# A change to a kernel

A Trainium2 kernel in raw Bass. Each change is traced through the code before it is run; then its result is given, and at the end why.

## The inputs

The reference program's inputs, by name, type and shape:

~~~text
x: float32 [32, 64, 128]
ctx_1024: float32 [32, 64, 128]
L0_xattn_W_Q: float32 [16, 128, 8]
L0_xattn_W_K: float32 [16, 128, 8]
L0_xattn_W_V: float32 [16, 128, 8]
L0_xattn_g_w: float32 [128, 128]
L0_xattn_g_b: float32 [128]
L0_xattn_out_w: float32 [128, 128]
L0_xattn_out_b: float32 [128]
L0_ffn_Wg: float32 [128, 8]
L0_ffn_bg: float32 [8]
L0_ffn_W1: float32 [8, 128, 512]
L0_ffn_b1: float32 [8, 512]
L0_ffn_W2: float32 [8, 512, 128]
L0_ffn_b2: float32 [8, 128]
~~~

## The kernel

This version passes the check below. Parts that the changes do not touch are left out, as marked.

~~~python
from contextlib import ExitStack
import numpy as np
import concourse.bass as bass
from concourse import mybir
F32 = mybir.dt.float32
BF16 = mybir.dt.bfloat16
F16 = mybir.dt.float16
I32 = mybir.dt.int32
ALU = mybir.AluOpType
ACT = mybir.ActivationFunctionType
AX = mybir.AxisListType
P = 128
BATCH, SEQ, D = 32, 64, 128
HEADS, HD = 16, 8
TOKENS = BATCH * SEQ
TILES = TOKENS // P
UNIT = 2 * P
UNITS = TOKENS // UNIT
UB = UNIT // SEQ
GROUPS = 4
GH = HEADS // GROUPS
Q = 32
QUARTER = TOKENS // 4
QT = TILES // 4
EXPERTS, HIDDEN = 8, 512
HC = HIDDEN // P
SLOT_TILES = TILES + EXPERTS - 1
ROW = 2 * D + 1
EPS = 1e-5
RING = 12
NO_TOKEN = 1 << 16
CONST_PARTS = [("ident", P), ("rotary", 4 * SEQ), ("causal", SEQ), ("head_in_group", GH),
# ... lines 33 to 39 left out
CONST_WIDTH = _at
EARLY_CONSTS = CONST_AT["head_mean"][0]
ATTN_WEIGHTS = ["q", "q_pair_swapped", "k", "k_pair_swapped", "v_transposed", "gate", "out"]
def build(nc, x, ctx, w_attn, g_b, out_b, w_gate, b_gate, w1, b1, w2, b2, consts, out):
    stack = ExitStack()
    with stack:
        def sb(name, shape, dt=F32):
            return stack.enter_context(nc.sbuf_tensor(name, shape, dt))
        def bank(name):
            return stack.enter_context(nc.psum_tensor(name, [P, 512], F32))
        def sem(name):
            return stack.enter_context(nc.semaphore(name))
        token_rows = nc.dram_tensor("token_rows", [TOKENS, ROW], F32, kind="Internal").ap()
        cst = sb("cst", [P, CONST_WIDTH])
        wat = sb("wat", [P, len(ATTN_WEIGHTS), P])
        w_v = sb("w_v", [P, P])
        warm = sb("warm", [P, 512], BF16)
        unused = sb("unused", [P, 4])
        gate_bias = sb("gate_bias", [P, 1])
        out_bias = sb("out_bias", [P, D])
        router_bias = sb("router_bias", [P, 1])
# ... lines 61 to 82 left out
        ret_sum = [sb(f"ret_sum{j}", [P, GH - 1, P]) for j in range(2)]
        retT = sb("retT", [P, TOKENS])
        gateT = sb("gateT", [P, TOKENS])
        ret_gate = sb("ret_gate", [P, TOKENS])
        squares = x_all[:, :, :].rearrange("p t d -> p (t d)")
        head_std = sb("head_std", [P, UNIT])
        head_rstd = sb("head_rstd", [P, UNIT])
        attn = [sb(f"attn{r}", [P, QUARTER]) for r in range(2)]
        rows = sb("rows", [P, TILES, 2 * D])
        stats2 = sb("stats2", [P, TILES, 6])
        mean_var2 = sb("mean_var2", [P, TILES, 2])
        var_eps2 = sb("var_eps2", [P, TILES])
        std2 = sb("std2", [P, TILES])
        rstd2 = sb("rstd2", [P, TILES])
        shift2 = sb("shift2", [P, TILES])
        xn2T = retT
        logitsT = sb("logitsT", [P, 512])
        te = [P, TILES, EXPERTS]
# ... lines 101 to 125 left out
        in_tile = sb("in_tile", [P, TILES, SLOT_TILES], F16)
        in_lane = sb("in_lane", [P, TILES, P], F16)
# ... lines 128 to 133 left out
        w1_now = [sb(f"w1_now{r}", [P, HIDDEN]) for r in range(2)]
        hiddenT = [sb(f"hiddenT{r}", [P, HC, P]) for r in range(2)]
        y_bias = [sb(f"y_bias{r}", [P, D]) for r in range(2)]
        bank_t, bank_q, bank_k, bank_gv = (bank(f"bank_{n}") for n in ("t", "q", "k", "gv"))
        bank_s = [bank(f"bank_s{i}") for i in range(2)]
        bank_o = [bank(f"bank_o{i}") for i in range(2)]
        def const(name, *dims):
            at, width = CONST_AT[name]
            part = cst[:, at:at + width]
            if dims:
                part = part.rearrange("p (a b) -> p a b", a=dims[0])
            return part
        consts_in, late_consts_in, attn_w_in, bias_in, expert_w_in = map(
            sem, ("consts_in", "late_consts_in", "attn_w_in", "bias_in", "expert_w_in"))
        x_in = [sem(f"x_in{c}") for c in range(4)]
        ctx_ld = [sem(f"ctx_ld{r}") for r in range(2)]
        zeroed, warm_zeroed = map(sem, ("zeroed", "warm_zeroed"))
        xb_done = sem("xb_done")
        dve_step = sem("dve_step")
        var_done, std_done, rstd_done = map(sem, ("var_done", "std_done", "rstd_done"))
        wv_done, wv_copied = map(sem, ("wv_done", "wv_copied"))
        xn_done, xT_done, xcT_done = map(sem, ("xn_done", "xT_done", "xcT_done"))
        q_done, k_done, gv_done = map(sem, ("q_done", "k_done", "gv_done"))
        q_rotated, k_rotated, q_summed, k_summed = map(sem, ("q_rotated", "k_rotated", "q_summed", "k_summed"))
        qh_done, kg_done, gv_copied = map(sem, ("qh_done", "kg_done", "gv_copied"))
        scores_done, sim_done, av_done = map(sem, ("scores_done", "sim_done", "av_done"))
        head0_done, head_added, ret_done = map(sem, ("head0_done", "head_added", "ret_done"))
        squared, ret_gated, hvar_done, hstd_done, hrstd_done = map(
            sem, ("squared", "ret_gated", "hvar_done", "hstd_done", "hrstd_done"))
        spread_done, attn_done, proj_done, x1_done = map(sem, ("spread_done", "attn_done", "proj_done", "x1_done"))
        var2_done, std2_done, rstd2_done, xn2_done, xn2T_done, xn2T_copied = map(
            sem, ("var2_done", "std2_done", "rstd2_done", "xn2_done", "xn2T_done", "xn2T_copied"))
# ... lines 166 to 177 left out
        START = 4 + 1
# ... lines 179 to 182 left out
        def _(sp):
            x_tiles = x.rearrange("(t p) d -> p t d", p=P)
            ctx_units = ctx.rearrange("(m j p) d -> m p j d", p=P, j=2)
            def load_ctx(m, r):
                sp.wait_ge(xT_done, START + m - 1)
                sp.dma_start(ctx_in[r][:, :, :],
                             ctx_units[m] if isinstance(m, int)
                             else ctx_units[bass.ds(m, 1)].rearrange("m p j d -> (m p) j d")
                             ).then_inc(ctx_ld[r], 16)
            for c in range(4):
                sp.dma_start(x_all[:, QT * c:QT * c + QT, :], x_tiles[:, QT * c:QT * c + QT, :]).then_inc(x_in[c], 16)
                if c == 0:
                    load_ctx(0, 0)
                    sp.dma_start(wat[:, :, :], w_attn).then_inc(attn_w_in, 16)
            load_ctx(1, 1)
            sp.dma_start(out_bias[:, :], out_b.partition_broadcast(P)).then_inc(bias_in, 16)
            sp.dma_start(router_bias[:, :], b_gate).then_inc(bias_in, 16)
            sp.dma_start(router_w[:, :], w_gate).then_inc(bias_in, 16)
            sp.dma_start(cst[:, EARLY_CONSTS:CONST_WIDTH], consts[:, EARLY_CONSTS:CONST_WIDTH]).then_inc(late_consts_in, 16)
            for m in range(2, UNITS):
                load_ctx(m, m % 2)
# ... lines 204 to 216 left out
        def _(pool):
            for count in ring_counts:
                pool.sem_inc(count, START)
            for r in range(2):
                pool.memset(k_groups[r][:, :, :], 0.0).then_inc(zeroed, 1)
                pool.memset(v_batches[r][:, :, :, :], 0.0).then_inc(zeroed, 1)
            def add_k(m, r):
                pool.wait_ge(k_rotated, m + 1)
                pool.wait_ge(kg_done, START + m - 1)
                pool.tensor_tensor(k_sum[r][:, :], k_parts[:, 0, :], k_parts[:, 1, :], ALU.add).then_inc(k_summed, 1)
            add_k(0, 0)
            pool.wait_ge(bias_in, 64)
            for c in range(4):
                pool.wait_ge(x_in[c], 16)
                tiles = slice(QT * c, QT * c + QT)
                pool.tensor_tensor(x_plus_b[:, tiles, :], x_all[:, tiles, :],
                                   out_bias[:, :].unsqueeze(1).broadcast_to([P, QT, D]), ALU.add).then_inc(xb_done, 1)
                if c == 0:
                    add_k(1, 1)
# ... lines 236 to 238 left out
            for c in range(4):
                cols = slice(QUARTER * c, QUARTER * c + QUARTER)
                pool.wait_ge(ret_done, START + QT * (c + 1))
                pool.wait_ge(gv_copied, 2 * (c + 1))
                pool.tensor_tensor(ret_gate[:, cols], retT[:, cols], gateT[:, cols], ALU.mult).then_inc(ret_gated, 1)
            ts = [P, TILES, SLOT_TILES]
            pool.wait_ge(late_consts_in, 16)
            pool.wait_ge(is_tile_done, 1)
            pool.tensor_tensor(in_tile[:, :, :], is_tile[:, :, :], const("token_number").unsqueeze(2).broadcast_to(ts),
                               ALU.mult).then_inc(in_tile_done, 1)
            last_row = pool.to_reg(TOKENS - 1)
            pool.wait_ge(indices_done, 1)
            pool.wait_ge(rows_out, 64)
            pool.wait_ge(weights_out, 16)
            def gather(i):
                u = i % RING
                if i >= RING:
                    pool.wait_ge(scattered[u], 16 * (i // RING))
                pool.indirect_dma_start(out=got_rows[u][:, :], out_offset=None, in_=token_rows[:, :],
                                        in_offset=bass.IndirectOffsetOnAxis(ap=indices[:, 0, i:i + 1], axis=0),
                                        bounds_check=last_row, oob_is_err=False).then_inc(got[u], 16)
            def scatter(i):
                pool.wait_ge(out_done, i + 1)
                if i == 0:
                    pool.wait_ge(targets_done, 1)
                pool.indirect_dma_start(out=out[:, :],
                                        out_offset=bass.IndirectOffsetOnAxis(ap=indices[:, 1, i:i + 1], axis=0),
                                        in_=got_rows[i % RING][:, 0:D], in_offset=None,
                                        bounds_check=last_row, oob_is_err=False).then_inc(scattered[i % RING], 16)
            AHEAD = RING - 2
            for i in range(AHEAD):
# ... lines 270 to 277 left out
        def _(act):
# ... lines 279 to 282 left out
            def roots(tiles, step):
                act.wait_ge(var_done, step)
                nc.scalar.activation(std[:, tiles], mean_var[:, tiles, 1], ACT.Sqrt, bias=const("eps")).then_inc(std_done, 1)
# ... lines 286 to 290 left out
            def copy_transposed(m, r):
                act.wait_ge(xT_done, START + m + 1)
                act.wait_ge(gv_done, START + m - 1)
                nc.scalar.activation(xcT[r][:, :], bank_t[:, :], ACT.Copy).then_inc(xcT_done, 1)
            def split_q(m, r):
                act.wait_ge(q_summed, m + 1)
                act.wait_ge(scores_done, START + 4 * (m - 1))
                for h in range(GH):
                    last = nc.scalar.activation(q_heads[r][:, :, h, :], q_sum[r][:, :].rearrange("p (b i) -> p b i", b=UB),
                                                ACT.Copy, scale=head_mask[:, h:h + 1])
                last.then_inc(qh_done, 1)
            def split_k(m, r):
                act.wait_ge(k_summed, m + 1)
                act.wait_ge(scores_done, START + 4 * (m - 1))
                for g in range(GROUPS):
                    last = nc.scalar.activation(k_groups[r][Q * g:Q * g + Q, g, :], k_sum[r][Q * g:Q * g + Q, :], ACT.Copy)
                last.then_inc(kg_done, 1)
            def gate_and_values(m, r):
                act.wait_ge(gv_done, START + m + 1)
                act.wait_ge(av_done, START + 2 * (m - 1))
                nc.scalar.activation(gateT[:, bass.ds(m * UNIT, UNIT)], bank_gv[:, 0:UNIT], ACT.Silu,
                                     bias=gate_bias[:, 0:1])
                values = bank_gv[:, UNIT:2 * UNIT].rearrange("p (j f) -> p j f", j=2)
                nc.scalar.activation(v_batches[r][0:64, :, 0, :], values[0:64], ACT.Copy)
                nc.scalar.activation(v_batches[r][64:128, :, 1, :], values[64:128], ACT.Copy).then_inc(gv_copied, 1)
            def first_head(m, j):
                tile = 2 * m + j
                act.wait_ge(av_done, START + tile + 1)
                act.wait_ge(ret_done, START + tile)
                nc.scalar.activation(ret_sum[j][:, 0, :].rearrange("p (b i) -> p b i", b=2),
                                     bank_o[j][:, :].rearrange("p (b h i) -> p b h i", b=2, h=GH)[:, :, 0, :],
                                     ACT.Copy, scale=head_mask[:, 0:1]).then_inc(head0_done, 1)
            def unit(m, r, more=True):
                if more:
                    copy_transposed(m + 1, 1 - r)
                first_head(m, 0)
                if more:
                    split_q(m + 1, 1 - r)
                    split_k(m + 1, 1 - r)
                    gate_and_values(m + 1, 1 - r)
                first_head(m, 1)
            copy_transposed(0, 0)
            act.wait_ge(bias_in, 64)
            act.wait_ge(zeroed, 4)
            roots(slice(QT, TILES), 2)
            nc.scalar.activation(unused[:, 1:2], warm[:, 0:1], ACT.Silu)
            split_q(0, 0)
            gate_and_values(0, 0)
            with act.Fori(0, (UNITS - 2) // 2) as n:
                for r in range(2):
                    unit(2 * n + r, r)
            unit(UNITS - 2, 0)
            unit(UNITS - 1, 1, more=False)
            for c in range(4):
                cols = slice(QUARTER * c, QUARTER * c + QUARTER)
                act.wait_ge(ret_done, START + QT * (c + 1))
                act.wait_ge(xb_done, c + 1)
                nc.scalar.activation(squares[:, cols], retT[:, cols], ACT.Square).then_inc(squared, 1)
            act.wait_ge(hvar_done, 1)
            nc.scalar.activation(head_std[:, :], bank_t[:, 0:UNIT], ACT.Sqrt, bias=const("eps")).then_inc(hstd_done, 1)
            def copy_xn2T(c):
                act.wait_ge(xn2T_done, c + 1)
                nc.scalar.activation(xn2T[:, QUARTER * c:QUARTER * c + QUARTER], bank_s[c % 2][:, :], ACT.Copy
                                     ).then_inc(xn2T_copied, 1)
            act.wait_ge(late_consts_in, 16)
            nc.scalar.activation(before_ones[:, 0, :], const("before"), ACT.Copy).then_inc(converted, 1)
            nc.scalar.activation(before_ones[:, 1, :], const("ones"), ACT.Copy).then_inc(converted, 1)
            nc.scalar.activation(iota_h[:, :], const("iota"), ACT.Copy).then_inc(converted, 1)
            def roots2(c):
                act.wait_ge(var2_done, c + 1)
                nc.scalar.activation(std2[:, QT * c:QT * c + QT], mean_var2[:, QT * c:QT * c + QT, 1], ACT.Sqrt,
                                     bias=const("eps")).then_inc(std2_done, 1)
            def normalise2(c):
                act.wait_ge(rstd2_done, c + 1)
                for t in range(QT * c, QT * c + QT):
                    last = nc.scalar.activation(rows[:, t, 0:D], rows[:, t, D:2 * D], ACT.Identity,
                                                bias=shift2[:, t:t + 1], scale=rstd2[:, t:t + 1])
                last.then_inc(xn2_done, 1)
            for c in range(4):
                roots2(c)
                normalise2(c)
                if c >= 1:
                    copy_xn2T(c - 1)
            copy_xn2T(3)
            act.wait_ge(logitsT_done, 1)
            nc.scalar.activation(logitsT[:, 0:2 * P], bank_gv[:, 0:2 * P], ACT.Identity, bias=router_bias[:, 0:1]
                                 ).then_inc(logitsT_copied, 1)
            act.wait_ge(below_done, 1)
            nc.scalar.activation(powers[:, :, :], below_top[:, :, :], ACT.Exp).then_inc(powers_done, 1)
            nc.scalar.activation(unused[:, 2:3], warm[:, 0:1], ACT.Silu)
            act.wait_ge(expert_w_in, 64)
            act.wait_ge(indices_done, 1)
# ... lines 383 to 394 left out
        def _(dve):
            steps = [0]
            def chain(ins):
                steps[0] += 1
                ins.then_inc(dve_step, 1)
                dve.wait_ge(dve_step, steps[0])
            nc.vector.memset(warm[:, :], 0.0).then_inc(warm_zeroed, 1)
            def statistics(first, end):
                for t in range(first, end):
                    if t % QT == 0:
                        dve.wait_ge(x_in[t // QT], 16)
                    last = nc.vector.bn_stats(stats[:, t, :], x_all[:, t, :])
                return last
            def variances(first, end):
                for t in range(first, end):
                    last = nc.vector.bn_aggr(mean_var[:, t, :], stats[:, t, :])
                last.then_inc(var_done, 1)
            def invert_std(first, end, step):
                dve.wait_ge(std_done, step)
                nc.vector.reciprocal(rstd[:, first:end], std[:, first:end]).then_inc(rstd_done, 1)
                dve.wait_ge(rstd_done, step)
            chain(statistics(0, QT))
# ... lines 417 to 430 left out
            def rotate(parts, bank, table):
                return nc.vector.tensor_tensor(
                    parts[:, :, :].rearrange("p s (b i) -> p s b i", b=UB),
                    bank[:, :].rearrange("p (s b i) -> p s b i", s=2, b=UB),
                    rotary[:, table:table + 2, :].unsqueeze(2).broadcast_to([P, 2, UB, SEQ]), ALU.mult)
            def rotate_qk(m, r):
                dve.wait_ge(q_done, m + 1)
                dve.wait_ge(q_summed, m)
                rotate(q_parts, bank_q, 0).then_inc(q_rotated, 1)
                dve.wait_ge(k_done, m + 1)
                dve.wait_ge(k_summed, m)
                rotate(k_parts, bank_k, 2).then_inc(k_rotated, 1)
                dve.wait_ge(q_rotated, m + 1)
                dve.wait_ge(qh_done, START + m - 1)
                nc.vector.tensor_tensor(q_sum[r][:, :], q_parts[:, 0, :], q_parts[:, 1, :], ALU.add
                                        ).then_inc(q_summed, 1)
            def mask_scores(m, j):
                tile = 2 * m + j
                for gp in range(2):
                    dve.wait_ge(scores_done, START + 4 * m + 2 * j + gp + 1)
                    if gp == 0:
                        dve.wait_ge(av_done, START + tile)
                    nc.vector.tensor_tensor(sim[j][:, gp, :].rearrange("p (h i) -> p h i", i=SEQ),
                                            bank_s[gp][:, :].rearrange("p (h i) -> p h i", i=SEQ),
                                            causal, ALU.mult).then_inc(sim_done, 1)
            def add_heads(m, j):
                tile = 2 * m + j
                products = bank_o[j][:, :].rearrange("p (b h i) -> p b h i", b=2, h=GH)
                dve.wait_ge(head0_done, tile + 1)
                for h in range(1, GH):
                    if h > 1:
                        dve.wait_ge(head_added, 2 * tile + h - 1)
                    before = ret_sum[j][:, h - 1, :].rearrange("p (b i) -> p b i", b=2)
                    after = ret_sum[j][:, h, :] if h < GH - 1 else retT[:, bass.ds(tile * P, P)]
                    ins = nc.vector.scalar_tensor_tensor(
                        out=after.rearrange("p (b i) -> p b i", b=2), in0=products[:, :, h, :],
                        scalar=head_mask[:, h:h + 1], in1=before, op0=ALU.mult, op1=ALU.add)
                    ins.then_inc(head_added if h < GH - 1 else ret_done, 1)
            def unit(m, r, more=1):
                mask_scores(m, 0)
                if more:
                    rotate_qk(m + 1, 1 - r)
                add_heads(m, 0)
                mask_scores(m, 1)
                if more == 2 or more is True:
                    normalise(m + 2, r)
                add_heads(m, 1)
# ... lines 478 to 484 left out
            dve.wait_ge(k_summed, 1)
            dve.wait_ge(zeroed, 4)
            for g in range(GROUPS):
                last = nc.vector.tensor_copy(k_groups[0][Q * g:Q * g + Q, g, :], k_sum[0][Q * g:Q * g + Q, :])
            last.then_inc(kg_done, 1)
            with dve.Fori(0, (UNITS - 2) // 2) as n:
                for r in range(2):
                    unit(2 * n + r, r, more=2)
            unit(UNITS - 2, 0, more=1)
            unit(UNITS - 1, 1, more=0)
            dve.wait_ge(hstd_done, 1)
            nc.vector.reciprocal(head_rstd[:, :], head_std[:, :]).then_inc(hrstd_done, 1)
            def close_attention(c):
                dve.wait_ge(spread_done, c + 1)
                dve.wait_ge(ret_gated, c + 1)
                if c >= 2:
                    dve.wait_ge(proj_done, c - 1)
                nc.vector.tensor_tensor(attn[c % 2][:, :], (bank_q, bank_k)[c % 2][:, :],
                                        ret_gate[:, QUARTER * c:QUARTER * c + QUARTER], ALU.mult
                                        ).then_inc(attn_done, 1)
            def residual(c):
                tiles = slice(QT * c, QT * c + QT)
                dve.wait_ge(proj_done, c + 1)
                dve.wait_ge(xb_done, c + 1)
                nc.vector.tensor_tensor(rows[:, tiles, D:2 * D],
                                        bank_o[c % 2][:, :].rearrange("p (t d) -> p t d", d=D),
                                        x_plus_b[:, tiles, :], ALU.add).then_inc(x1_done, 1)
                dve.wait_ge(x1_done, c + 1)
                for t in range(QT * c, QT * c + QT):
                    last = nc.vector.bn_stats(stats2[:, t, :], rows[:, t, D:2 * D])
                chain(last)
                for t in range(QT * c, QT * c + QT):
                    last = nc.vector.bn_aggr(mean_var2[:, t, :], stats2[:, t, :])
                last.then_inc(var2_done, 1)
            def invert_std2(c):
                tiles = slice(QT * c, QT * c + QT)
                dve.wait_ge(std2_done, c + 1)
                chain(nc.vector.reciprocal(rstd2[:, tiles], std2[:, tiles]))
                nc.vector.scalar_tensor_tensor(out=shift2[:, tiles], in0=mean_var2[:, tiles, 0], scalar=-1.0,
                                               in1=rstd2[:, tiles], op0=ALU.mult, op1=ALU.mult).then_inc(rstd2_done, 1)
            close_attention(0)
            close_attention(1)
            for c in range(4):
                residual(c)
                if c + 2 < 4:
                    close_attention(c + 2)
                invert_std2(c)
            dve.wait_ge(late_consts_in, 16)
            dve.wait_ge(bias_in, 64)
            dve.wait_ge(logitsT_done, 1)
            nc.vector.tensor_scalar(logitsT[:, 2 * P:4 * P], bank_o[0][:, 0:2 * P], router_bias[:, 0:1], None, ALU.add
                                    ).then_inc(logitsT_copied, 1)
            dve.wait_ge(logits_turned, 1)
            def by_quarter(a):
                return a[:, :, :].rearrange("p (c k) e -> p c k e", c=4)
            logits = bank_t[:, :].rearrange("p (k c e) -> p c k e", k=QT, c=4)[:, :, :, 0:EXPERTS]
            chain(nc.vector.tensor_reduce(top[:, :].rearrange("p (c k) -> p c k", c=4), logits, AX.X, ALU.max))
            top_b = top[:, :].rearrange("p (c k) -> p c k", c=4).unsqueeze(3).broadcast_to([P, 4, QT, EXPERTS])
            nc.vector.tensor_tensor(by_quarter(below_top), logits, top_b, ALU.subtract).then_inc(below_done, 1)
            dve.wait_ge(below_done, 1)
            chain(nc.vector.scalar_tensor_tensor(
                out=rank_of_top[:, :, :], in0=below_top[:, :, :], scalar=0.0,
# ... lines 547 to 551 left out
            chain(nc.vector.tensor_reduce(power_sum[:, :], powers[:, :, :], AX.X, ALU.add))
            nc.vector.reciprocal(top_weight[:, :], power_sum[:, :]).then_inc(weight_done, 1)
            dve.wait_ge(chosen_done, 1)
            dve.wait_ge(ranks_done, 1)
# ... lines 556 to 587 left out
            chain(nc.vector.tensor_tensor(past_end[:, :, :],
                                          const("iota")[:, 0:SLOT_TILES].unsqueeze(2).broadcast_to(se),
                                          end_tile[:, :].unsqueeze(1).broadcast_to(se), ALU.is_ge))
            chain(nc.vector.tensor_reduce(tile_expert_f[:, :], past_end[:, :, :], AX.X, ALU.add))
            chain(nc.vector.tensor_scalar(tile_expert[:, :], tile_expert_f[:, :], float(EXPERTS - 1), None, ALU.min))
            dve.wait_ge(inverse_done, 1)
            inverse = bank_gv[:, 0:SLOT_TILES]
            nc.vector.tensor_scalar(indices[:, 0, :], inverse, 1.0, 0.0, ALU.subtract, ALU.max).then_inc(indices_done, 1)
            chain(nc.vector.tensor_scalar(no_token[:, :], inverse, 0.0, float(NO_TOKEN), ALU.is_equal, ALU.mult))
            nc.vector.scalar_tensor_tensor(out=indices[:, 1, :], in0=no_token[:, :], scalar=-1.0, in1=inverse,
                                           op0=ALU.add, op1=ALU.add).then_inc(targets_done, 1)
            dve.wait_ge(expert_w_in, 64)
            dve.wait_ge(indices_done, 1)
            def fetch_w1(i, r):
                e = dve.value_load(tile_expert[0:1, bass.ds(i, 1)], min_val=0, max_val=EXPERTS - 1)
                dve.wait_ge(hidden_done, START + i - 1)
                nc.vector.tensor_copy(w1_now[r][:, :], w1_all[:, bass.ds(e * HIDDEN, HIDDEN)]).then_inc(w1_copied, 1)
            def copy_slotT(i, r):
                dve.wait_ge(slotT_done, i + 1)
                dve.wait_ge(hidden_done, START + i - 1)
                nc.vector.tensor_copy(slotT[r][:, :], bank_s[r][:, 0:P]).then_inc(slotT_copied, 1)
            def finish(i, r, u):
                e = dve.value_load(tile_expert[0:1, bass.ds(i, 1)], min_val=0, max_val=EXPERTS - 1)
# ... lines 611 to 614 left out
                nc.vector.scalar_tensor_tensor(out=got_rows[u][:, 0:D], in0=y_bias[r][:, :],
                                               scalar=got_rows[u][:, 2 * D:ROW], in1=got_rows[u][:, D:2 * D],
                                               op0=ALU.mult, op1=ALU.add).then_inc(out_done, 1)
            for i in range(2):
                fetch_w1(i, i)
# ... lines 620 to 625 left out
        @block.tensor
        def _(pe):
            mm = nc.tensor.matmul
            ident = const("ident")
            def keep_warm(n):
                for _ in range(n):
                    mm(bank_s[0][:, :], warm[:, 0:P], warm[:, :], start=True, stop=True)
            pe.wait_ge(warm_zeroed, 1)
            keep_warm(11)
            pe.wait_ge(consts_in, 16)
            pe.wait_ge(attn_w_in, 16)
            mm(bank_gv[:, 0:P], wat[:, 4, :], const("centre"), start=True, stop=True).then_inc(wv_done, 1)
            def turn(m, r, round_):
                pe.wait_ge(xn_done, m + 1)
                pe.wait_ge(ctx_ld[r], 16 * (round_ + 1))
                pe.wait_ge(xcT_done, m)
                for s, src in enumerate((xn[r], ctx_in[r])):
                    for j in range(2):
                        at = s * UNIT + j * P
                        last = nc.tensor.transpose(bank_t[:, at:at + P], src[:, j, :], ident)
                last.then_inc(xT_done, 1)
            def project_qk(m, r):
                pe.wait_ge(xcT_done, m + 1)
                for bank, w, src, free, done in ((bank_q, 0, 0, q_rotated, q_done), (bank_k, 2, UNIT, k_rotated, k_done)):
                    pe.wait_ge(free, m)
                    for s in range(2):
                        last = mm(bank[:, s * UNIT:s * UNIT + UNIT], wat[:, w + s, :], xcT[r][:, src:src + UNIT],
                                  start=True, stop=True)
                    last.then_inc(done, 1)
            def project_gv(m, r):
                pe.wait_ge(gv_copied, m)
                mm(bank_gv[:, 0:UNIT], wat[:, 5, :], xcT[r][:, 0:UNIT], start=True, stop=True)
                for j in range(2):
                    last = mm(bank_gv[:, UNIT + P * j:UNIT + P * j + P],
                              xcT[r][:, UNIT + P * j:UNIT + P * j + P], w_v[:, :], start=True, stop=True)
                last.then_inc(gv_done, 1)
            def scores(m, r, j):
                if j == 0:
                    pe.wait_ge(qh_done, START + m + 1)
                    pe.wait_ge(kg_done, START + m + 1)
                for gp in range(2):
                    pe.wait_ge(sim_done, START + 4 * m + 2 * j + gp - 1)
                    for b in range(2):
                        for gi in range(2):
                            at = j * P + b * SEQ
                            last = mm(bank_s[gp][SEQ * b:SEQ * b + SEQ, 256 * gi:256 * gi + 256],
                                      k_groups[r][:, 2 * gp + gi, at:at + SEQ],
                                      q_heads[r][:, 2 * j + b, :, :].rearrange("p h i -> p (h i)"),
                                      start=True, stop=True)
                    last.then_inc(scores_done, 1)
            def products(m, r, j):
                tile = 2 * m + j
                if j == 0:
                    pe.wait_ge(gv_copied, m + 1)
                pe.wait_ge(sim_done, START + 4 * m + 2 * j + 2)
                pe.wait_ge(ret_done, START + tile)
                for b in range(2):
                    for g in range(GROUPS):
                        last = mm(bank_o[j][Q * g:Q * g + Q, 256 * b:256 * b + 256],
                                  v_batches[r][:, j, b, Q * g:Q * g + Q],
                                  sim[j][:, g // 2, 256 * (g % 2):256 * (g % 2) + 256], start=True, stop=True)
                last.then_inc(av_done, 1)
            def unit(m, r, next_round, more=True):
                if more:
                    turn(m + 1, 1 - r, next_round)
                scores(m, r, 0)
                if more:
                    project_qk(m + 1, 1 - r)
                products(m, r, 0)
                scores(m, r, 1)
                if more:
                    project_gv(m + 1, 1 - r)
                products(m, r, 1)
            keep_warm(2)
            turn(0, 0, 0)
            project_qk(0, 0)
            pe.wait_ge(wv_copied, 1)
            project_gv(0, 0)
            with pe.Fori(0, (UNITS - 2) // 2) as n:
                unit(2 * n, 0, n)
                unit(2 * n + 1, 1, n + 1)
            unit(UNITS - 2, 0, UNITS // 2 - 1)
            unit(UNITS - 1, 1, 0, more=False)
            pe.wait_ge(late_consts_in, 16)
            pe.wait_ge(xcT_done, UNITS)
            for c in range(4):
                pe.wait_ge(squared, c + 1)
                for h in range(2):
                    at = QUARTER * c + UNIT * h
                    last = mm(bank_t[Q * c:Q * c + Q, 0:UNIT], const("head_mean", 2)[:, h, :], squares[:, at:at + UNIT],
                              start=(h == 0), stop=(h == 1))
            last.then_inc(hvar_done, 1)
            keep_warm(9)
            def spread(c):
                if c >= 2:
                    pe.wait_ge(attn_done, c - 1)
                for h in range(2):
                    last = mm((bank_q, bank_k)[c % 2][:, UNIT * h:UNIT * h + UNIT], const("spread", UNITS)[:, 2 * c + h, :],
                              head_rstd[:, :], start=True, stop=True)
                last.then_inc(spread_done, 1)
            def project_out(c):
                pe.wait_ge(attn_done, c + 1)
                if c >= 2:
                    pe.wait_ge(x1_done, c - 1)
                for t in range(QT):
                    last = mm(bank_o[c % 2][:, P * t:P * t + P], attn[c % 2][:, P * t:P * t + P], wat[:, 6, :],
                              start=True, stop=True)
                last.then_inc(proj_done, 1)
            def turn_xn2(c):
                pe.wait_ge(xn2_done, c + 1)
                if c >= 2:
                    pe.wait_ge(xn2T_copied, c - 1)
                for t in range(QT):
                    last = nc.tensor.transpose(bank_s[c % 2][:, P * t:P * t + P], rows[:, QT * c + t, 0:D], ident)
                last.then_inc(xn2T_done, 1)
            def route(c):
                pe.wait_ge(xn2T_copied, c + 1)
                pe.wait_ge(x1_done, 3)
                for h, bank in enumerate((bank_gv, bank_o[0])):
                    at = QUARTER * c + 2 * P * h
                    last = mm(bank[Q * c:Q * c + Q, 0:2 * P], router_w[:, :], xn2T[:, at:at + 2 * P], start=True, stop=True)
                return last
            pe.wait_ge(bias_in, 64)
            pe.wait_ge(hrstd_done, 1)
            spread(0)
            spread(1)
            for c in range(4):
                project_out(c)
                if c + 2 < 4:
                    spread(c + 2)
                if c >= 2:
                    turn_xn2(c - 2)
                if c >= 3:
                    route(c - 3)
            turn_xn2(2)
            route(1)
            turn_xn2(3)
            route(2)
            route(3).then_inc(logitsT_done, 1)
            pe.wait_ge(logitsT_copied, 2)
            for k in range(QT):
                last = nc.tensor.transpose(bank_t[:, P * k:P * k + P], logitsT[:, P * k:P * k + P], ident)
            last.then_inc(logits_turned, 1)
            pe.wait_ge(chosen_done, 1)
            chosen_cols = chosen[:, :, :].rearrange("p t e -> p (t e)")
            pe.wait_ge(converted, 3)
            mm(bank_q[:, 0:P], before_ones[:, 0, :], chosen_cols, start=True, stop=True)
            mm(bank_k[:, 0:P].rearrange("p (e t) -> p e t", e=EXPERTS), before_ones[:, 1, :],
               chosen[:, :, :].rearrange("p t e -> p e t"), start=True, stop=True).then_inc(ranks_done, 1)
            pe.wait_ge(in_tile_done, 1)
            pe.wait_ge(lanes_done, 1)
            for t in range(TILES):
                last = mm(bank_gv[:, 0:SLOT_TILES], in_lane[:, t, :], in_tile[:, t, :],
                          start=(t == 0), stop=(t == TILES - 1))
            last.then_inc(inverse_done, 1)
            keep_warm(9)
            pe.wait_ge(expert_w_in, 64)
            pe.wait_ge(indices_done, 1)
            def turn_rows(i, r, u, round_):
                pe.wait_ge(got[u], 16 * (round_ + 1))
                pe.wait_ge(slotT_copied, START + i - 1)
                nc.tensor.transpose(bank_s[r][:, 0:P], got_rows[u][:, 0:D], ident).then_inc(slotT_done, 1)
            def first_layer(i, r):
                pe.wait_ge(slotT_copied, START + i + 1)
                pe.wait_ge(w1_copied, i + 1)
                pe.wait_ge(silu_done, START + i - 1)
                for c in range(HC):
                    last = mm((bank_q, bank_k)[r][:, P * c:P * c + P], w1_now[r][:, P * c:P * c + P], slotT[r][:, :],
                              start=True, stop=True)
                last.then_inc(hidden_done, 1)
            def second_layer(i, r):
                e = pe.value_load(tile_expert[0:1, bass.ds(i, 1)], min_val=0, max_val=EXPERTS - 1)
                pe.wait_ge(silu_done, START + i + 1)
                pe.wait_ge(y_biased, START + i - 1)
                for c in range(HC):
                    last = mm(bank_o[r][:, 0:D], hiddenT[r][:, c, :], w2_all[:, bass.ds((e * HC + c) * D, D)],
                              start=(c == 0), stop=(c == HC - 1))
                last.then_inc(y_done, 1)
# ... lines 804 to 812 left out
def constants():
# ... lines 814 to 835 left out
    head_mean = np.concatenate([mean_of_head, nothing, nothing, mean_of_head], axis=1)
    spread = np.concatenate([((quad == m // 2) & (lane // HEADS == m % 2))[:, None] *
                             ((lane % HEADS)[:, None] == head[None, :]) for m in range(UNITS)], axis=1)
    full = {
# ... lines 840 to 849 left out
        "iota": np.tile(p, (P, 1)),
        "token_number": P * np.arange(TILES)[None, :] + p[:, None] + 1,
        "expert_rank": np.tile(EXPERTS - np.arange(EXPERTS), (P, 1)),
        "tile_edge": np.tile(P * np.arange(TILES), (P, 1)),
        "not_first_tile": np.tile(np.arange(EXPERTS * TILES) % TILES != 0, (P, 1)),
# ... lines 855 to 857 left out
        at, width = CONST_AT[name]
        out[:, at:at + width] = full[name]
    return out
def kernel(x, ctx_1024, L0_xattn_W_Q, L0_xattn_W_K, L0_xattn_W_V, L0_xattn_g_w, L0_xattn_g_b, L0_xattn_out_w,
# ... lines 862 to 864 left out
    def per_head(w):
        return np.asarray(w).transpose(1, 0, 2).reshape(D, D)
# ... lines 867 to 871 left out
    router_bias = np.zeros((4, Q), np.float32)
# ... lines 873 to 889 left out
    for name, a in arrays.items():
        ins[f"in_{name}"] = np.ascontiguousarray(a)
        args.append(nc.dram_tensor(f"in_{name}", a.shape, mybir.dt.from_np(a.dtype), kind="ExternalInput").ap())
    out = nc.dram_tensor("out", (TOKENS, D), F32, kind="ExternalOutput").ap()
# ... lines 894 to 897 left out
~~~

## The check

Each version is built for the chip and then run in the instruction-level simulator with its race detector on. The run must end, and the outputs must be finite and agree with the reference within bounds. A version can fail by a data race, a semaphore race, a deadlock, NaN or inf, wrong values, a read of memory that it has not written, or a refusal by the build. The simulator fills memory that was never written with NaN and refuses most reads of bytes that still belong to an earlier tile. The race detector takes semaphore waits and drains, with what follows from them, as order. Queue order serves between TensorE's matmuls and transposes, except in the row-tile case below; on another engine it does not order a compute instruction's write after an earlier compute instruction's read, whatever the distance. It also counts as data races, when nothing orders them, two engines on one PSUM bank and 32-partition quadrant, reads included; two matmuls from different row tiles of one tiling mode into one bank and quadrant; and two Pool instructions in which different Q7 cores both read or both write the same 16 partitions, the cores being counted from each operand's start partition. A wait on an engine's compute instruction covers its earlier compute instructions. Most reads of SBUF or PSUM bytes last written under another tensor's name are refused, padding included.

## Change 1, to the kernel above

~~~diff
--- before.py
+++ after.py
@@ -16,6 +16,7 @@
 TILES = TOKENS // P
 UNIT = 2 * P
 UNITS = TOKENS // UNIT
+EARLY = 3
 UB = UNIT // SEQ
 GROUPS = 4
 GH = HEADS // GROUPS
@@ -86,12 +87,11 @@
         ret_gate = sb("ret_gate", [P, TOKENS])
         squares = x_all[:, :, :].rearrange("p t d -> p (t d)")
         head_std = sb("head_std", [P, UNIT])
-        head_rstd = sb("head_rstd", [P, UNIT])
+        head_rstd = [sb(f"head_rstd{k}", [P, UNIT]) for k in range(2)]
         attn = [sb(f"attn{r}", [P, QUARTER]) for r in range(2)]
         rows = sb("rows", [P, TILES, 2 * D])
         stats2 = sb("stats2", [P, TILES, 6])
         mean_var2 = sb("mean_var2", [P, TILES, 2])
-        var_eps2 = sb("var_eps2", [P, TILES])
         std2 = sb("std2", [P, TILES])
         rstd2 = sb("rstd2", [P, TILES])
         shift2 = sb("shift2", [P, TILES])
@@ -137,6 +137,9 @@
         bank_t, bank_q, bank_k, bank_gv = (bank(f"bank_{n}") for n in ("t", "q", "k", "gv"))
         bank_s = [bank(f"bank_s{i}") for i in range(2)]
         bank_o = [bank(f"bank_o{i}") for i in range(2)]
+        proj_banks = [bank_gv, bank_s[0]]
+        turn2_banks = [bank_s[1], bank_o[0]]
+        logit_banks = [bank_t, bank_o[1]]
         def const(name, *dims):
             at, width = CONST_AT[name]
             part = cst[:, at:at + width]
@@ -147,7 +150,7 @@
             sem, ("consts_in", "late_consts_in", "attn_w_in", "bias_in", "expert_w_in"))
         x_in = [sem(f"x_in{c}") for c in range(4)]
         ctx_ld = [sem(f"ctx_ld{r}") for r in range(2)]
-        zeroed, warm_zeroed = map(sem, ("zeroed", "warm_zeroed"))
+        zeroed, warm_zeroed, head_zeroed = map(sem, ("zeroed", "warm_zeroed", "head_zeroed"))
         xb_done = sem("xb_done")
         dve_step = sem("dve_step")
         var_done, std_done, rstd_done = map(sem, ("var_done", "std_done", "rstd_done"))
@@ -220,6 +223,8 @@
             for r in range(2):
                 pool.memset(k_groups[r][:, :, :], 0.0).then_inc(zeroed, 1)
                 pool.memset(v_batches[r][:, :, :, :], 0.0).then_inc(zeroed, 1)
+            for k in range(2):
+                pool.memset(head_rstd[k][:, :], 0.0).then_inc(head_zeroed, 1)
             def add_k(m, r):
                 pool.wait_ge(k_rotated, m + 1)
                 pool.wait_ge(kg_done, START + m - 1)
@@ -339,23 +344,39 @@
             with act.Fori(0, (UNITS - 2) // 2) as n:
                 for r in range(2):
                     unit(2 * n + r, r)
-            unit(UNITS - 2, 0)
-            unit(UNITS - 1, 1, more=False)
-            for c in range(4):
+            def square(c):
                 cols = slice(QUARTER * c, QUARTER * c + QUARTER)
                 act.wait_ge(ret_done, START + QT * (c + 1))
                 act.wait_ge(xb_done, c + 1)
                 nc.scalar.activation(squares[:, cols], retT[:, cols], ACT.Square).then_inc(squared, 1)
-            act.wait_ge(hvar_done, 1)
-            nc.scalar.activation(head_std[:, :], bank_t[:, 0:UNIT], ACT.Sqrt, bias=const("eps")).then_inc(hstd_done, 1)
-            def copy_xn2T(c):
-                act.wait_ge(xn2T_done, c + 1)
-                nc.scalar.activation(xn2T[:, QUARTER * c:QUARTER * c + QUARTER], bank_s[c % 2][:, :], ACT.Copy
-                                     ).then_inc(xn2T_copied, 1)
+            def head_roots(k, bank, lanes):
+                act.wait_ge(hvar_done, k + 1)
+                nc.scalar.activation(head_std[lanes, :], bank[lanes, 0:UNIT], ACT.Sqrt, bias=const("eps")[lanes]
+                                     ).then_inc(hstd_done, 1)
+            last = UNITS - 1
+            copy_transposed(last, 1)
+            act.wait_ge(xn_done, UNITS)
+            for c in range(EARLY):
+                square(c)
+            first_head(last - 1, 0)
+            head_roots(0, bank_gv, slice(0, Q * EARLY))
+            split_q(last, 1)
+            split_k(last, 1)
+            gate_and_values(last, 1)
+            nc.scalar.activation(unused[:, 3:4], warm[:, 0:1], ACT.Sqrt)
+            first_head(last - 1, 1)
+            first_head(last, 0)
             act.wait_ge(late_consts_in, 16)
             nc.scalar.activation(before_ones[:, 0, :], const("before"), ACT.Copy).then_inc(converted, 1)
             nc.scalar.activation(before_ones[:, 1, :], const("ones"), ACT.Copy).then_inc(converted, 1)
             nc.scalar.activation(iota_h[:, :], const("iota"), ACT.Copy).then_inc(converted, 1)
+            first_head(last, 1)
+            square(EARLY)
+            head_roots(1, bank_t, slice(Q * EARLY, P))
+            def copy_xn2T(c):
+                act.wait_ge(xn2T_done, c + 1)
+                nc.scalar.activation(xn2T[:, QUARTER * c:QUARTER * c + QUARTER], turn2_banks[c % 2][:, :], ACT.Copy
+                                     ).then_inc(xn2T_copied, 1)
             def roots2(c):
                 act.wait_ge(var2_done, c + 1)
                 nc.scalar.activation(std2[:, QT * c:QT * c + QT], mean_var2[:, QT * c:QT * c + QT, 1], ACT.Sqrt,
@@ -373,7 +394,7 @@
                     copy_xn2T(c - 1)
             copy_xn2T(3)
             act.wait_ge(logitsT_done, 1)
-            nc.scalar.activation(logitsT[:, 0:2 * P], bank_gv[:, 0:2 * P], ACT.Identity, bias=router_bias[:, 0:1]
+            nc.scalar.activation(logitsT[:, 0:2 * P], logit_banks[0][:, 0:2 * P], ACT.Identity, bias=router_bias[:, 0:1]
                                  ).then_inc(logitsT_copied, 1)
             act.wait_ge(below_done, 1)
             nc.scalar.activation(powers[:, :, :], below_top[:, :, :], ACT.Exp).then_inc(powers_done, 1)
@@ -490,10 +511,9 @@
             with dve.Fori(0, (UNITS - 2) // 2) as n:
                 for r in range(2):
                     unit(2 * n + r, r, more=2)
-            unit(UNITS - 2, 0, more=1)
-            unit(UNITS - 1, 1, more=0)
-            dve.wait_ge(hstd_done, 1)
-            nc.vector.reciprocal(head_rstd[:, :], head_std[:, :]).then_inc(hrstd_done, 1)
+            def invert_heads(k, lanes, first=0, end=UNIT):
+                dve.wait_ge(hstd_done, k + 1)
+                return nc.vector.reciprocal(head_rstd[k][lanes, first:end], head_std[lanes, first:end])
             def close_attention(c):
                 dve.wait_ge(spread_done, c + 1)
                 dve.wait_ge(ret_gated, c + 1)
@@ -507,7 +527,7 @@
                 dve.wait_ge(proj_done, c + 1)
                 dve.wait_ge(xb_done, c + 1)
                 nc.vector.tensor_tensor(rows[:, tiles, D:2 * D],
-                                        bank_o[c % 2][:, :].rearrange("p (t d) -> p t d", d=D),
+                                        proj_banks[c % 2][:, :].rearrange("p (t d) -> p t d", d=D),
                                         x_plus_b[:, tiles, :], ALU.add).then_inc(x1_done, 1)
                 dve.wait_ge(x1_done, c + 1)
                 for t in range(QT * c, QT * c + QT):
@@ -522,22 +542,42 @@
                 chain(nc.vector.reciprocal(rstd2[:, tiles], std2[:, tiles]))
                 nc.vector.scalar_tensor_tensor(out=shift2[:, tiles], in0=mean_var2[:, tiles, 0], scalar=-1.0,
                                                in1=rstd2[:, tiles], op0=ALU.mult, op1=ALU.mult).then_inc(rstd2_done, 1)
+            last = UNITS - 1
+            early = slice(0, Q * EARLY)
+            mask_scores(last - 1, 0)
+            rotate_qk(last, 1)
+            add_heads(last - 1, 0)
+            dve.wait_ge(head_zeroed, 2)
+            invert_heads(0, early, 0, UNIT // 2)
+            mask_scores(last - 1, 1)
+            invert_heads(0, early, UNIT // 2, UNIT).then_inc(hrstd_done, 1)
+            add_heads(last - 1, 1)
+            mask_scores(last, 0)
             close_attention(0)
             close_attention(1)
-            for c in range(4):
-                residual(c)
-                if c + 2 < 4:
-                    close_attention(c + 2)
-                invert_std2(c)
+            add_heads(last, 0)
+            residual(0)
+            mask_scores(last, 1)
+            close_attention(2)
+            add_heads(last, 1)
+            residual(1)
+            invert_heads(1, slice(Q * EARLY, P)).then_inc(hrstd_done, 1)
+            invert_std2(0)
+            close_attention(3)
+            residual(2)
+            invert_std2(1)
+            residual(3)
+            invert_std2(2)
+            invert_std2(3)
             dve.wait_ge(late_consts_in, 16)
             dve.wait_ge(bias_in, 64)
             dve.wait_ge(logitsT_done, 1)
-            nc.vector.tensor_scalar(logitsT[:, 2 * P:4 * P], bank_o[0][:, 0:2 * P], router_bias[:, 0:1], None, ALU.add
+            nc.vector.tensor_scalar(logitsT[:, 2 * P:4 * P], logit_banks[1][:, 0:2 * P], router_bias[:, 0:1], None, ALU.add
                                     ).then_inc(logitsT_copied, 1)
             dve.wait_ge(logits_turned, 1)
             def by_quarter(a):
                 return a[:, :, :].rearrange("p (c k) e -> p c k e", c=4)
-            logits = bank_t[:, :].rearrange("p (k c e) -> p c k e", k=QT, c=4)[:, :, :, 0:EXPERTS]
+            logits = bank_gv[:, :].rearrange("p (k c e) -> p c k e", k=QT, c=4)[:, :, :, 0:EXPERTS]
             chain(nc.vector.tensor_reduce(top[:, :].rearrange("p (c k) -> p c k", c=4), logits, AX.X, ALU.max))
             top_b = top[:, :].rearrange("p (c k) -> p c k", c=4).unsqueeze(3).broadcast_to([P, 4, QT, EXPERTS])
             nc.vector.tensor_tensor(by_quarter(below_top), logits, top_b, ALU.subtract).then_inc(below_done, 1)
@@ -591,7 +631,7 @@
             chain(nc.vector.tensor_reduce(tile_expert_f[:, :], past_end[:, :, :], AX.X, ALU.add))
             chain(nc.vector.tensor_scalar(tile_expert[:, :], tile_expert_f[:, :], float(EXPERTS - 1), None, ALU.min))
             dve.wait_ge(inverse_done, 1)
-            inverse = bank_gv[:, 0:SLOT_TILES]
+            inverse = bank_o[0][:, 0:SLOT_TILES]
             nc.vector.tensor_scalar(indices[:, 0, :], inverse, 1.0, 0.0, ALU.subtract, ALU.max).then_inc(indices_done, 1)
             chain(nc.vector.tensor_scalar(no_token[:, :], inverse, 0.0, float(NO_TOKEN), ALU.is_equal, ALU.mult))
             nc.vector.scalar_tensor_tensor(out=indices[:, 1, :], in0=no_token[:, :], scalar=-1.0, in1=inverse,
@@ -629,7 +669,7 @@
             ident = const("ident")
             def keep_warm(n):
                 for _ in range(n):
-                    mm(bank_s[0][:, :], warm[:, 0:P], warm[:, :], start=True, stop=True)
+                    mm(bank_s[1][:, :], warm[:, 0:P], warm[:, :], start=True, stop=True)
             pe.wait_ge(warm_zeroed, 1)
             keep_warm(11)
             pe.wait_ge(consts_in, 16)
@@ -704,31 +744,28 @@
             with pe.Fori(0, (UNITS - 2) // 2) as n:
                 unit(2 * n, 0, n)
                 unit(2 * n + 1, 1, n + 1)
-            unit(UNITS - 2, 0, UNITS // 2 - 1)
-            unit(UNITS - 1, 1, 0, more=False)
-            pe.wait_ge(late_consts_in, 16)
-            pe.wait_ge(xcT_done, UNITS)
-            for c in range(4):
-                pe.wait_ge(squared, c + 1)
-                for h in range(2):
-                    at = QUARTER * c + UNIT * h
-                    last = mm(bank_t[Q * c:Q * c + Q, 0:UNIT], const("head_mean", 2)[:, h, :], squares[:, at:at + UNIT],
-                              start=(h == 0), stop=(h == 1))
-            last.then_inc(hvar_done, 1)
-            keep_warm(9)
+            def variances(k, bank, quarters):
+                for c in quarters:
+                    pe.wait_ge(squared, c + 1)
+                    for h in range(2):
+                        at = QUARTER * c + UNIT * h
+                        last = mm(bank[Q * c:Q * c + Q, 0:UNIT], const("head_mean", 2)[:, h, :], squares[:, at:at + UNIT],
+                                  start=(h == 0), stop=(h == 1))
+                last.then_inc(hvar_done, 1)
             def spread(c):
+                pe.wait_ge(hrstd_done, 1 + c // EARLY)
                 if c >= 2:
                     pe.wait_ge(attn_done, c - 1)
                 for h in range(2):
                     last = mm((bank_q, bank_k)[c % 2][:, UNIT * h:UNIT * h + UNIT], const("spread", UNITS)[:, 2 * c + h, :],
-                              head_rstd[:, :], start=True, stop=True)
+                              head_rstd[c // EARLY][:, :], start=True, stop=True)
                 last.then_inc(spread_done, 1)
             def project_out(c):
                 pe.wait_ge(attn_done, c + 1)
                 if c >= 2:
                     pe.wait_ge(x1_done, c - 1)
                 for t in range(QT):
-                    last = mm(bank_o[c % 2][:, P * t:P * t + P], attn[c % 2][:, P * t:P * t + P], wat[:, 6, :],
+                    last = mm(proj_banks[c % 2][:, P * t:P * t + P], attn[c % 2][:, P * t:P * t + P], wat[:, 6, :],
                               start=True, stop=True)
                 last.then_inc(proj_done, 1)
             def turn_xn2(c):
@@ -736,35 +773,54 @@
                 if c >= 2:
                     pe.wait_ge(xn2T_copied, c - 1)
                 for t in range(QT):
-                    last = nc.tensor.transpose(bank_s[c % 2][:, P * t:P * t + P], rows[:, QT * c + t, 0:D], ident)
+                    last = nc.tensor.transpose(turn2_banks[c % 2][:, P * t:P * t + P], rows[:, QT * c + t, 0:D], ident)
                 last.then_inc(xn2T_done, 1)
             def route(c):
                 pe.wait_ge(xn2T_copied, c + 1)
-                pe.wait_ge(x1_done, 3)
-                for h, bank in enumerate((bank_gv, bank_o[0])):
+                pe.wait_ge(hstd_done, 2)
+                for h, bank in enumerate(logit_banks):
                     at = QUARTER * c + 2 * P * h
                     last = mm(bank[Q * c:Q * c + Q, 0:2 * P], router_w[:, :], xn2T[:, at:at + 2 * P], start=True, stop=True)
                 return last
+            pe.wait_ge(late_consts_in, 16)
             pe.wait_ge(bias_in, 64)
-            pe.wait_ge(hrstd_done, 1)
+            last = UNITS - 1
+            turn(last, 1, UNITS // 2 - 1)
+            scores(last - 1, 0, 0)
+            project_qk(last, 1)
+            pe.wait_ge(gv_copied, UNITS - 1)
+            variances(0, bank_gv, range(EARLY))
+            products(last - 1, 0, 0)
+            scores(last - 1, 0, 1)
+            pe.wait_ge(hstd_done, 1)
+            project_gv(last, 1)
+            products(last - 1, 0, 1)
+            pe.wait_ge(q_rotated, UNITS)
+            pe.wait_ge(k_rotated, UNITS)
+            scores(last, 1, 0)
             spread(0)
             spread(1)
-            for c in range(4):
-                project_out(c)
-                if c + 2 < 4:
-                    spread(c + 2)
-                if c >= 2:
-                    turn_xn2(c - 2)
-                if c >= 3:
-                    route(c - 3)
+            products(last, 1, 0)
+            project_out(0)
+            scores(last, 1, 1)
+            spread(2)
+            products(last, 1, 1)
+            project_out(1)
+            variances(1, bank_t, range(EARLY, 4))
+            project_out(2)
+            turn_xn2(0)
+            spread(3)
+            turn_xn2(1)
+            route(0)
+            project_out(3)
+            route(1)
             turn_xn2(2)
-            route(1)
+            route(2)
             turn_xn2(3)
-            route(2)
             route(3).then_inc(logitsT_done, 1)
             pe.wait_ge(logitsT_copied, 2)
             for k in range(QT):
-                last = nc.tensor.transpose(bank_t[:, P * k:P * k + P], logitsT[:, P * k:P * k + P], ident)
+                last = nc.tensor.transpose(bank_gv[:, P * k:P * k + P], logitsT[:, P * k:P * k + P], ident)
             last.then_inc(logits_turned, 1)
             pe.wait_ge(chosen_done, 1)
             chosen_cols = chosen[:, :, :].rearrange("p t e -> p (t e)")
@@ -775,7 +831,7 @@
             pe.wait_ge(in_tile_done, 1)
             pe.wait_ge(lanes_done, 1)
             for t in range(TILES):
-                last = mm(bank_gv[:, 0:SLOT_TILES], in_lane[:, t, :], in_tile[:, t, :],
+                last = mm(bank_o[0][:, 0:SLOT_TILES], in_lane[:, t, :], in_tile[:, t, :],
                           start=(t == 0), stop=(t == TILES - 1))
             last.then_inc(inverse_done, 1)
             keep_warm(9)
~~~

### Trace

**Step 1, the hunks in order.**
- `EARLY = 3`.
- `head_rstd` becomes two [128, 256] buffers; `var_eps2` goes.
- New bank lists: `proj_banks` (gv, s0), `turn2_banks` (s1, o0), `logit_banks` (t, o1).
- New semaphore `head_zeroed`; Pool zeroes both `head_rstd`.
- ACT: units 6 and 7 are written out by hand, with `square(0..2)` and `head_roots(0)` inside; `copy_xn2T` and the logit copy change banks.
- DVE: `invert_heads`, the last two units interleaved with attention closing; `logits` moves to `bank_gv`, `inverse` to `bank_o[0]`.
- PE: `keep_warm` moves to s1; `variances` is split; `spread`, `project_out`, `turn_xn2` and `route` move; the tail is reordered.

Constants: UNITS 8, QT 4, START 5, last 7.

**Step 2, early squares.** `squares` is `x_all`. Could `square(c)` overwrite x still needed? `normalise` is left out, but its count is `xn_done`, and the loop's final DVE trips call it for units 6 and 7. `act.wait_ge(xn_done, UNITS)` covers that and the earlier DVE statistics; `xb_done >= c + 1` covers Pool's read. `square(2)` waits `ret_done >= 17`, which is tiles 0 to 11, all finished in the loop. The buffer is free.

**Step 3, variances in `bank_gv`.** PE waits `gv_copied >= 7`, so unit 6's values have left the bank. Matmuls write quadrants 0 to 2, columns 0:256, starting a group per quadrant. ACT `head_roots(0)` reads lanes 0:96 after `hvar_done >= 1`. `project_gv(7)` would overwrite them, but `pe.wait_ge(hstd_done, 1)` stands directly before it. `head_mean` begins the late constants, and `late_consts_in` is waited on at the top of the tail. No bank conflict.

**Step 4, who fills `head_rstd`.** `spread` reads all 128 partitions of each copy. Copy 0 has 0:96 from two reciprocals and 96:128 from Pool's memset; copy 1 is the complement. DVE waits `head_zeroed >= 2` before writing, and only the second half's reciprocal increments `hrstd_done`; a wait on it covers the first half. PE's wait `1 + c // EARLY` gives 1, 1, 1, 2. The zero rows meet zero weights for other quadrants, so neither NaN nor a wrong sum arises. `head_std` halves use disjoint partitions; start partitions are 0 and 96, and `const("eps")[lanes]` matches them.

**Step 5, unit 6 and 7 waits.** Could ACT and PE block one another?
- ACT `copy_transposed(7)` needs `turn(7)`; then the squares; PE variances then `products(6,0,0)`, which meets `first_head(6,0)`. `hvar_done` comes before that product, so `head_roots(0)` follows.
- DVE `rotate_qk(7)` needs `project_qk(7)`; Pool's `add_k` lets `split_k` run. Half of `invert_heads(0)` needs `hstd_done` 1, then `mask_scores(6,1)` lets `products(6,0,1)` go.
- `scores(7,1,0)` needs `qh_done` and `kg_done` at 13, posted by `split_q` and `split_k`. `products(7,1,0)` needs `sim_done` 35, from `mask_scores(7,0)`, and `ret_done` 19, from `add_heads(6,1)` before it.

Every required increment has an earlier issuer.

**Step 6, closing inside unit 7.** `close_attention(0)` needs `spread(0)`, issued before `products(7,1,0)`. `add_heads(7,0)` then needs that product through `first_head(7,0)`. `residual(0)` needs `project_out(0)`, issued before `scores(7,1,1)`. `mask_scores(7,1)` needs those scores. `close_attention(2)` needs `spread(2)`: `attn_done >= 1`, `ret_gated >= 3`, and Pool's third product needs only tiles 0 to 11 and `gv_copied` 6. Then `add_heads(7,1)` raises `ret_done` to 21, `residual(1)` meets `project_out(1)`, and `square(3)`, `variances(1)`, `head_roots(1)`, `invert_heads(1)` follow in turn. That order runs through.

**Step 7, the rest of the tail.** `turn_xn2(0)` needs `invert_std2(0)`, after `invert_heads(1)`. `spread(3)` lets `close_attention(3)` run. `turn_xn2(1)` needs `invert_std2(1)`, after `residual(2)`, whose `project_out(2)` is earlier. ACT copies xn2T 0 after `normalise2(1)`, so `route(0)` goes; `project_out(3)` precedes `route(1)`, whose copy 1 sits behind `normalise2(2)` and so behind `residual(3)`. Copy 2 needs `turn_xn2(2)`, before `route(2)`. No cycle.

**Step 8, each moved bank.**
- `bank_gv` for `project_out(0)`: last reader is `gate_and_values(7)`; `products(7,1,0)` waits `gv_copied >= 8` just before.
- `bank_q`, `bank_k` for `spread`: explicit `q_rotated` and `k_rotated` at 8.
- s0 and s1: `products(7,1,1)` waits `sim_done` 37, both last masks.
- o0 for `turn_xn2(1)`: the same product waits `ret_done >= 20`, tile 14, and its DVE instructions waited on ACT's `head0_done`.
- t and o1 for `route`: `hstd_done >= 2`, and ACT reached that after `ret_done >= 21`.
- Reuse: `x1_done >= c - 1`, `xn2T_copied >= c - 1`.

The removed `xcT_done >= 8` before writing `bank_t` is replaced by `squared >= 4`, later on ACT than `copy_transposed(7)`. The PSUM page of the Trainium skill asks for guarding by bank and quadrant; each pair has a wait.

**Step 9, routing end.** The logit transposes into `bank_gv` follow `logitsT_copied >= 2`, issued on DVE after all residual reads. `inverse` in `bank_o[0]` follows `xn2T_copied >= 4` from `route(3)`. Danger: `second_layer(0,0)` also writes `bank_o[0]`, and DVE's last read of `inverse` increments only `targets_done`, while PE waits only `indices_done`. But `first_layer` waits `w1_copied >= i + 1`, from `fetch_w1`, later on DVE than that read. Covered. `keep_warm(9)` into s1 follows copy 2 by ACT.

**Step 10, the xn2T alias.** `retT` is overwritten by `copy_xn2T(c)`. Pool's read is behind `ret_gated`, `attn_done`, `proj_done`, `x1_done`. ACT's own `square` read needs more than queue order; `xn2T_done` rests on PE's wait for `xn2_done`, an ACT increment later than all four squares. Ordered.

**Step 11, small things.** `last` as a unit number is shadowed by local names inside the helpers. `unused[:, 3:4]` lies within width 4. The conversions moved before `first_head(7,1)`; where `before_ones` and `iota_h` are declared is left out, as are any other uses of `var_eps2`. Space grows by under 1 KiB.

**Step 12, weighing.** No access stands unordered and no wait lacks an issuer. The riskiest new access is PE's reuse of `bank_o[0]` after `inverse`, closed by `pe.wait_ge(w1_copied, i + 1)`. The remaining doubt is in omitted declarations. The forecast is a pass.

Verdict before the run: it passes the check (chance of passing: 84 in 100).

### Result

The version passed the check.

## Why change 1 passed

A near version failed with a data race:

~~~text
RaceCondition: Serialization hazard (Pool instruction with Q7 core 6 writing SBUF partitions 96-111 then Pool instruction with Q7 core 0 writing SBUF partitions 96-111): the earlier instruction is Pool instruction #8 and engine Pool is only synchronized with Pool instructions through #4 when the current instruction issues; two Q7 cores both reading, or both writing, the same 16 SBUF partitions at the same time can corrupt data and hang the Pool engine (seen on trn2 hardware). Make the Pool engine wait for the earlier instruction's completion before it issues the current one.
Earlier instruction:
[cut]
~~~

From that version to this one:

~~~diff
--- before.py
+++ after.py
@@ -224,6 +224,6 @@
                 pool.memset(k_groups[r][:, :, :], 0.0).then_inc(zeroed, 1)
                 pool.memset(v_batches[r][:, :, :, :], 0.0).then_inc(zeroed, 1)
-            pool.memset(head_rstd[0][Q * EARLY:P, :], 0.0).then_inc(head_zeroed, 1)
-            pool.memset(head_rstd[1][0:Q * EARLY, :], 0.0).then_inc(head_zeroed, 1)
+            for k in range(2):
+                pool.memset(head_rstd[k][:, :], 0.0).then_inc(head_zeroed, 1)
             def add_k(m, r):
                 pool.wait_ge(k_rotated, m + 1)
@@ -548,4 +548,5 @@
             rotate_qk(last, 1)
             add_heads(last - 1, 0)
+            dve.wait_ge(head_zeroed, 2)
             invert_heads(0, early, 0, UNIT // 2)
             mask_scores(last - 1, 1)
@@ -783,5 +784,4 @@
                 return last
             pe.wait_ge(late_consts_in, 16)
-            pe.wait_ge(head_zeroed, 2)
             pe.wait_ge(bias_in, 64)
             last = UNITS - 1
~~~

The place most easily broken is the zero fill of `head_rstd` on Pool. Each copy is written by DVE on one lane range only, yet `spread` reads all 128 partitions, so Pool must fill the rest. The passing version does it with `pool.memset(head_rstd[k][:, :], 0.0)`: both operands start at partition 0, like the `k_groups` and `v_batches` fills before them, so a given partition keeps the same Q7 core throughout.

The near version filled `head_rstd[0]` only on `[Q * EARLY:P, :]`, which starts at 96. Cores count from the operand's start, so core 0 wrote partitions 96-111 there. The message pairs that with an earlier Pool instruction, #8, whose core 6 wrote 96-111, with no Pool wait between; core 6 on 96-111 means an operand of #8 that starts at partition 0, as the full-height memsets before it do; the message is cut before it names #8.

Full fills now overlap the lanes DVE writes, so they must be ordered before those writes: `dve.wait_ge(head_zeroed, 2)` before the first `invert_heads` does so, and DVE's earlier waits on `k_summed`, raised by Pool's later `tensor_tensor`, cover the fills too. The second copy's later reciprocal follows on the same engine. PE's own `head_zeroed` wait could go, because `hrstd_done` follows the DVE wait. The deciding rule, two cores on the same 16 partitions, comes from the message and the stated check.

On a chip. No chip run of this version is shown, and a pass in the simulator leaves that open.

The trace in hindsight. Steps 4 and 8 carry the forecast: step 4 closes the fill against the reciprocals, citing "DVE waits `head_zeroed >= 2` before writing". It did not test the Q7 core split of the added memsets, the fault of the near version, so that risk was left unexamined.

Step 11, "Space grows by under 1 KiB", holds per partition: one more [P, 256] F32 buffer adds 1024 bytes, less 64 for `var_eps2`, so 960.

The pass settles the doubts of step 11 about left-out declarations and step 2's reliance on the omitted `normalise`, for the simulator.

To carry over. When a change adds Pool instructions on a partition slice near others with no wait between, count the Q7 cores from each operand's start partition; when it widens a fill instead, look for the wait that orders the fill before the other engine's write.
